# A change to a kernel

A Trainium2 kernel in raw Bass. Each change is traced through the code before it is run; then its result is given, and at the end why.

## The inputs

From the reference program:

~~~python
kernel_name = 'mk_decoder_postln_d2_seqx_r8_d99d10'
~~~

The reference program's inputs, by name, type and shape:

~~~text
x: float32 [64, 128, 128]
ctx_1024: float32 [64, 77, 128]
fside_BxSxS2_0: float32 [64, 128, 77]
mask_BxSxS2_ik1: int32 [64, 128, 77]
L0_attn_fw_Win: float32 [128, 512]
L0_attn_fw_convw: float32 [256, 4]
L0_attn_fw_convb: float32 [256]
L0_attn_fw_Wx: float32 [256, 40]
L0_attn_fw_Wdt: float32 [8, 256]
L0_attn_fw_bdt: float32 [256]
L0_attn_fw_Alog: float32 [256, 16]
L0_attn_fw_D: float32 [256]
L0_attn_fw_Wout: float32 [256, 128]
L0_attn_bw_Win: float32 [128, 512]
L0_attn_bw_convw: float32 [256, 4]
L0_attn_bw_convb: float32 [256]
L0_attn_bw_Wx: float32 [256, 40]
L0_attn_bw_Wdt: float32 [8, 256]
L0_attn_bw_bdt: float32 [256]
L0_attn_bw_Alog: float32 [256, 16]
L0_attn_bw_D: float32 [256]
L0_attn_bw_Wout: float32 [256, 128]
L0_attn_fwn_w: float32 [128]
L0_attn_fwn_b: float32 [128]
L0_attn_fin_w: float32 [128]
L0_attn_fin_b: float32 [128]
L0_attn_ff_W1: float32 [128, 256]
L0_attn_ff_b1: float32 [256]
L0_attn_ff_W2: float32 [256, 128]
L0_attn_ff_b2: float32 [128]
L0_xattn_wq_k: float32 [128, 128]
L0_xattn_wq_b: float32 [128]
L0_xattn_wk_k: float32 [128, 128]
L0_xattn_wk_b: float32 [128]
L0_xattn_wv_k: float32 [128, 128]
L0_xattn_wv_b: float32 [128]
L0_xattn_wo_k: float32 [128, 128]
L0_xattn_wo_b: float32 [128]
L0_ffn_ln1_g: float32 [128]
L0_ffn_ln1_b: float32 [128]
L0_ffn_ln2_g: float32 [128]
L0_ffn_ln2_b: float32 [128]
L0_ffn_wq: float32 [128, 128]
L0_ffn_bq: float32 [128]
L0_ffn_wk: float32 [128, 128]
L0_ffn_bk: float32 [128]
L0_ffn_wv: float32 [128, 128]
L0_ffn_bv: float32 [128]
L0_ffn_wo: float32 [128, 128]
L0_ffn_bo: float32 [128]
L0_ffn_gate_w: float32 [128, 8]
L0_ffn_gate_b: float32 [8]
L0_ffn_w1: float32 [8, 128, 512]
L0_ffn_b1: float32 [8, 512]
L0_ffn_w2: float32 [8, 512, 128]
L0_ffn_b2: float32 [8, 128]
L1_attn_Wq: float32 [128, 128]
L1_attn_Wk: float32 [128, 128]
L1_attn_Wv: float32 [128, 128]
L1_attn_Wo: float32 [128, 128]
L1_attn_qn_w: float32 [8]
L1_attn_kn_w: float32 [8]
L1_xattn_wq_w: float32 [128, 128]
L1_xattn_wq_b: float32 [128]
L1_xattn_wk_w: float32 [128, 128]
L1_xattn_wk_b: float32 [128]
L1_xattn_wv_w: float32 [128, 128]
L1_xattn_wv_b: float32 [128]
L1_xattn_wo_w: float32 [128, 128]
L1_xattn_wo_b: float32 [128]
L1_ffn_clip_x: float32 [1]
L1_ffn_clip_down: float32 [1]
L1_ffn_w_gate: float32 [352, 128]
L1_ffn_w_up: float32 [352, 128]
L1_ffn_w_down: float32 [128, 352]
~~~

## The kernel

This version passes the check below. Parts that the changes do not touch are left out, as marked.

~~~python
from contextlib import ExitStack
import numpy as np
import concourse.bass as bass
from concourse import mybir
F32 = mybir.dt.float32
BF16 = mybir.dt.bfloat16
I32 = mybir.dt.int32
ALU = mybir.AluOpType
ACT = mybir.ActivationFunctionType
AX = mybir.AxisListType
P = 128
B, S, D = 64, 128, 128
S2 = 77
H, DH = 16, 8
GB = 4
NG = B // GB
GT = GB * S
# ... lines 18 to 21 left out
        self.sem, self.per = sem, per
    def at(self, t, j=0):
        v = t * self.per + j
        return max(v, 0) if isinstance(v, int) else v
class Chain:
    def __init__(self, sem):
        self.sem, self.base, self.n = sem, 0, 0
    def start(self, base):
        self.base, self.n = base, 0
    def next(self):
        self.n += 1
        return self.base + self.n
def looped(eng, sem, turns, per, prologue, body, tail):
    chain = Chain(sem)
    prologue(eng, chain)
    base = chain.n
    chain.start(base)
    body(eng, chain, 0)
    base += chain.n
    with eng.Fori(1, turns - 1) as i:
        chain.start((i - 1) * per + base)
        body(eng, chain, i)
    assert chain.n == per, chain.n
    base += (turns - 2) * per
    chain.start(base)
    body(eng, chain, turns - 1)
    chain.start(base + chain.n)
    tail(eng, chain)
def attention(nc, const, banks, tag, x_in, x_out, wq, wk, wv, wo, scale, bq=None, bk=None, bv=None, bo=None,
              ctx=None, mask=None, gate=None, ln=None, rms=None, normed=True):
    sk = S if ctx is None else S2
# ... lines 53 to 63 stand in the diff
        slot = {"x": -8, "qt": -7, "kt": -6, "qn": -3, "kn": -2, "v": 3}
        later = {"v": 1, "high": 0, "middle": 1, "squares": 0, "root": 1, "norm": 2}
    elif ln is not None:
        slot, later = {"x": -5, "q": -4, "k": -3, "v": 3}, {"v": 3, "high": 1, "middle": 2}
# ... lines 68 to 75 left out
    LOADS = 1 + (ctx is not None) + (mask is not None)
# ... lines 77 to 79 left out
    with ExitStack() as st:
        def sb(name, shape, dt=F32):
            return st.enter_context(nc.sbuf_tensor(f"{tag}_{name}", shape, dt))
        def sem(name, per=1):
            return Count(nc.alloc_semaphore(f"{tag}_{name}"), per)
        dram_q = nc.dram_tensor(f"{tag}_q_parts", (2, PARTS, P, GT), BF16, kind="Internal").ap()
        dram_k = nc.dram_tensor(f"{tag}_k_parts", (2, sum(K_TIMES), P, kt), BF16, kind="Internal").ap()
# ... lines 87 to 94 left out
        mi = sb("mi", [P, GB, S2], I32) if mask is not None else None
        hidden = sb("hidden", [P, 2, GB, S2], BF16) if mask is not None else None
        hide = sb("hide", [P, 2, P], BF16) if mask is not None else None
# ... lines 98 to 100 left out
        cT = sb("cT", [P, kt]) if ctx is not None else xT
        qf = sb("qf", [P, 2, GT])
        qr = sb("qr", [P, 2, GT])
        qp = sb("qp", [P, 2, PARTS, GT], BF16)
        qtok = sb("qtok", [P, 2, GB, D]) if rms else None
        sq = sb("sq", [P, 2, GB * D]) if rms else None
        ms = sb("ms", [P, 3, 2, GB * H]) if rms else None
        eps = sb("eps", [P, 1]) if rms else None
        Qs = sb("Qs", [P, 2, H, GT], BF16)
        Ks = sb("Ks", [P, 2, H, kt], BF16)
        vS = sb("vS", [P, 2, GB, D])
        vB = sb("vB", [P, 2, H, VT])
        sm = sb("sm", [P, 2, H, S2]) if mask is not None else None
        den = sb("den", [P, 8, H]) if gate is not None else None
        nm = sb("nm", [P, 2, 3, H])
        nmp = sb("nmp", [P, 2, PARTS, H], BF16)
        nmT = sb("nmT", [P, 2, S], BF16)
        pT = sb("pT", [P, 2, H, S])
        ou = sb("ou", [P, 2, S])
        rden = sb("rden", [P, H])
        on = sb("on", [P, D])
# ... lines 122 to 127 left out
        s_w = sem("weights"); s_setup = sem("setup"); s_zero = sem("zeroed"); s_xp = sem("x_loaded"); s_xr = [sem(f"residual_loaded{l}", 16) for l in range(2)]
        s_xpfree = sem("x_used"); s_pb = sem("proj_written", NU); s_pf = sem("proj_evacuated", NU)
        s_hi = sem("hi_ready", 2); s_r1 = sem("rest1_ready", 2)
        s_mid = sem("mid_ready", 2); s_lo = sem("lo_ready", 2)
        s_ps = sem("parts_stored", 16 * (PARTS + 1)); s_stk = [sem(f"stack_loaded{l}", 16 * (PARTS + 1)) for l in range(2)]
# ... lines 133 to 139 stand in the diff
        s_ot = sem("out_turned"); s_on = sem("out_normed"); s_o2 = sem("out_turned_back"); s_oT = sem("oT")
        s_y = sem("y"); s_r = sem("residual"); s_v = sem("var"); s_pw = sem("pow"); s_xo = sem("x_done") if normed else s_r
        s_xb = sem("residual_biased"); s_store = sem("stored"); s_bq = sem("q_bias_scaled"); s_dve = nc.alloc_semaphore(f"{tag}_dve_done")
        s_pool = nc.alloc_semaphore(f"{tag}_pool_chain")
        s_step = nc.alloc_semaphore(f"{tag}_passed")
        s_use = s_st if gate is None else s_S
# ... lines 146 to 152 stand in the diff
        o_g = x_out.rearrange("(g b) t d -> g t b d", b=GB)
# ... lines 154 to 159 stand in the diff
        def _(sp):
            n = 0
            def load_w(dst, src):
# ... lines 163 to 171 left out
            if bv is not None:
                load_w(bvb[:], bv.rearrange("(a d) -> a d", a=1).to_broadcast([P, D]))
            if bo is not None:
                load_w(bob[:], bo.rearrange("(a d) -> a d", a=1).to_broadcast([P, D]))
            if ln is not None:
                for j, t in enumerate(ln):
                    load_w(lnw[:, j, :], t.rearrange("(a d) -> a d", a=1).to_broadcast([P, D]))
            def load_x(g, par):
# ... lines 180 to 184 left out
                if mask is not None:
                    sp.dma_start(mi[:], mask.rearrange("(g b) t d -> g t b d", b=GB)[g]).then_inc(s_xp.sem, 16)
            def load_gate(g, par):
                if gate is not None:
                    sp.wait_ge(s_pg.sem, s_pg.at((g - 1) * GB))
                    sp.sem_inc(s_step, 1)
                    sp.dma_start(gp[:, par], gate.rearrange("(g b) t d -> g t b d", b=GB)[g]).then_inc(s_gp[par].sem, 16)
# ... lines 192 to 201 left out
            def fill_stack(g, par):
                def fill(stack_rows, parts):
# ... lines 204 to 237 left out
            sp.wait_ge(s_zero.sem, NZ)
# ... lines 239 to 247 left out
        def _(pe):
# ... lines 249 to 253 left out
            def prep(u, g, par):
                use(g, u)
                if u == "x":
# ... lines 257 to 260 left out
                    for b in range(GB):
                        src = xn[:, b, :] if ln is not None else xp[:, par, b, :]
                        ins = pe.transpose(bankP[:, b * S:(b + 1) * S], src, ident[:])
                if u == "c":
                    for b in range(GB):
                        ins = pe.transpose(bankP[:, b * S2:(b + 1) * S2], cx[0:S2, b, :], ident[0:S2, 0:S2])
                if u == "q":
                    ins = pe.matmul(bankP[:], w[:, 0, :], xT[:], start=True, stop=True)
                if u == "k":
                    ins = pe.matmul(bankP[:, 0:kt], w[:, 1, :], cT[:], start=True, stop=True)
                if u in ("qt", "kt"):
# ... lines 272 to 274 left out
                if u in ("qn", "kn"):
                    t = 0 if u == "qn" else 1
                    pe.wait_ge(s_qn.sem, s_qn.at(g, t + 1))
                    for b in range(GB):
                        ins = pe.transpose(bankP[:, b * S:(b + 1) * S], qtok[:, t, b, :], ident[:])
                if u == "v":
                    for b in range(GB):
                        ins = pe.matmul(bankP[0:sk, b * D:(b + 1) * D], cT[:, b * sk:(b + 1) * sk], w[:, 2, :],
                                        start=True, stop=True)
                done(ins)
            def scores(i, lb, c):
                b, l, q = 8 * i + lb, lb // GB, lb % GB
                if c == 0 and q == 0:
                    pe.wait_ge(s_stk[l].sem, s_stk[l].at(i + 1))
                    if mask is not None:
                        pe.wait_ge(s_neg.sem, s_neg.at(2 * i + l + 1))
                pe.wait_ge(s_read.sem, s_read.at(b, c + 1 - 2))
                if mask is not None:
                    o = bankS[c % 2][:, 0:4 * sk].rearrange("p (h k) -> p h k", h=4)
# ... lines 294 to 303 stand in the diff
                pe.wait_ge(s_r.sem, s_r.at(b - 3))
                pe.sem_inc(s_step, 1)
                pe.transpose(bankMb[0:PARTS * H, 0:S], nmp[:, lb % 2].rearrange("p a h -> p (a h)"),
# ... lines 307 to 320 stand in the diff
                pe.wait_ge(s_ev.sem, s_ev.at(b, c + 1 - 2))
                for h in range(4):
                    ins = pe.transpose(bankT[c % 2][0:sk, h * S:(h + 1) * S], sm[:, lb % 2, 4 * c + h, :], ident[:])
                ins.then_inc(s_tw.sem, 1)
            def values(b, lb, c):
# ... lines 326 to 328 left out
                if gate is not None:
                    pe.wait_ge(s_ev.sem, s_ev.at(b, c + 1))
                else:
                    pe.wait_ge(s_e.sem, s_e.at(b, c + 1))
# ... lines 333 to 337 left out
            def turn_out(b):
# ... lines 339 to 341 left out
                for half in range(2):
                    ins = pe.transpose(bankY[:, half * VW:(half + 1) * VW], ou[:, half, :], ident[:])
                ins.then_inc(s_ot.sem, 1)
            def turn_back(b):
                pe.wait_ge(s_on.sem, s_on.at(b + 1))
                pe.transpose(bankY[:, 0:S], on[:], ident[:]).then_inc(s_o2.sem, 1)
            def out(b):
                pe.wait_ge(s_oT.sem, s_oT.at(b + 1))
                pe.wait_ge(s_r.sem, s_r.at(b))
                if gate is None:
                    pe.wait_ge(s_nmT.sem, s_nmT.at(min(b + 4, B) if isinstance(b, int) else b + 4))
                pe.matmul(bankM[:, 0:D], oT[:], w[:, 3, :], start=True, stop=True).then_inc(s_y.sem, 1)
            def step(i, lb, c, live):
                b = 8 * i + lb
                if live(0):
                    scores(i, lb, c)
# ... lines 358 to 370 stand in the diff
                    turn_out(b - 3)
                if c == out_at and live(4):
                    out(b - 4)
                if c == 3 and live(3):
# ... lines 375 to 389 left out
            pe.wait_ge(s_zero.sem, NZ)
            if mask is not None:
# ... lines 392 to 395 left out
            turn(TURNS - 1, last=True)
            for k in range(TAIL):
                for c in range(4):
# ... lines 399 to 404 stand in the diff
                act.wait_ge(s_bq.sem, 1)
            def evac(g, u, dst, src, **k):
                act.wait_ge(s_pb.sem, s_pb.at(g, nu[u] + 1))
                act.activation(dst, src, ACT.Identity, **k).then_inc(s_pf.sem, 1)
            def prep(u, g, par):
                if u == "x":
                    evac(g, "x", xT[:], bankP[:])
                if u == "c":
                    evac(g, "c", cT[:], bankP[:, 0:kt])
                if u in ("qt", "kt"):
# ... lines 415 to 420 left out
                if u in ("q", "k", "qn", "kn"):
                    t = 0 if u[0] == "q" else 1
                    n, bias = ((GT, bq), (kt, bk))[t]
# ... lines 424 to 427 left out
                    elif bias is not None:
# ... lines 429 to 434 left out
            def exp(b, lm, c):
                p = lm % 2
                act.wait_ge(s_pv.sem, s_pv.at(b - 2, c + 1))
# ... lines 438 to 443 stand in the diff
                if c == 0:
                    act.wait_ge(s_tw.sem, s_tw.at(b - 1))
                    act.sem_inc(s_step, 1)
                for h in range(4 * c, 4 * c + 4):
                    ins = act.activation(sm[:, lm % 2, h, :], bankS[c % 2][:, (h - 4 * c) * S2:(h - 4 * c + 1) * S2], ACT.Exp, bias=nm[:, lm % 2, 0, h:h + 1],
                                         accum_out=den[:, lm, h:h + 1])
                ins.then_inc(s_e.sem, 1)
            def step(i, lb, c, live):
                b = 8 * i + lb
                if c == 0 and live(3):
                    act.wait_ge(s_pv.sem, s_pv.at(b - 3 + 1))
                    act.wait_ge(s_ot.sem, s_ot.at(b - 3))
                    act.activation(ou[:].rearrange("p a t -> p (a t)"), bankO[:, 0:2 * S], ACT.Copy).then_inc(s_ou.sem, 1)
                if gate is not None:
                    if c == 0 and live(1):
                        exp_rows(b - 1, (lb - 1) % 8, 3)
# ... lines 460 to 473 stand in the diff
                    if u != "v" and now:
                        prep(u, g, par)
                if rms:
                    now, g, par = due(slot["kt"] + later["root"], 4 * (lb % GB) + c, i, lb // GB, last)
# ... lines 478 to 493 left out
            turn(TURNS - 1, last=True)
            for k in range(TAIL):
                for c in range(4):
# ... lines 497 to 505 stand in the diff
            dve.wait_ge(s_setup.sem, 1)
            def front_stats(v, ch, g, par):
                v.wait_ge(s_xp.sem, (g + 1) * 16 * LOADS)
# ... lines 509 to 520 left out
            def front_norm(v, ch, g, par):
# ... lines 522 to 528 left out
                v.tensor_tensor(xn[:], xn[:], lnw[:, 0, :].unsqueeze(1).to_broadcast([P, GB, D]), ALU.mult).then_inc(ch.sem, 1)
                v.wait_ge(ch.sem, ch.next())
                v.sem_inc(s_xpfree.sem, 1)
                v.tensor_tensor(xn[:], xn[:], lnw[:, 1, :].unsqueeze(1).to_broadcast([P, GB, D]), ALU.add).then_inc(s_xn.sem, 1)
# ... lines 533 to 536 left out
            def squares(v, ch, g, t):
                v.wait_ge(s_sq.sem, s_sq.at(g, t + 1))
                v.wait_ge(s_rt.sem, s_rt.at(g))
                v.tensor_reduce(ms[:, 0, t, :].rearrange("p (b h) -> p b h", h=H),
                                sq[:, t, :].rearrange("p (b d h) -> p b h d", d=DH, h=H), AX.X, ALU.add).then_inc(s_ms.sem, 1)
            def rms_norm(v, ch, g):
# ... lines 543 to 545 left out
                for t in range(2):
                    v.wait_ge(s_pf.sem, s_pf.at(g, nu["qt" if t == 0 else "kt"] + 1))
                    q4 = qtok[:, t].rearrange("p b (d h) -> p b d h", d=DH)
                    v.tensor_tensor(q4, q4, ms[:, 2, t, :].rearrange("p (b h) -> p b h", h=H).unsqueeze(2).to_broadcast([P, GB, DH, H]), ALU.mult).then_inc(s_qn.sem, 1)
# ... lines 550 to 558 left out
            def value_rows(v, ch, g, par):
# ... lines 560 to 562 left out
                if bv is not None:
                    ins = v.tensor_tensor(vS[0:sk, par], src, bvb[0:sk, :].unsqueeze(1).to_broadcast([sk, GB, D]), ALU.add)
                else:
                    ins = v.tensor_copy(vS[0:sk, par], src)
# ... lines 567 to 573 left out
            if mask is not None:
                work += [(1, masks)]
            if rms:
                work += [(slot["qt"] + later["squares"], lambda v, ch, g, par: squares(v, ch, g, 0)),
                         (slot["kt"] + later["squares"], lambda v, ch, g, par: squares(v, ch, g, 1)),
                         (slot["kt"] + later["norm"], lambda v, ch, g, par: rms_norm(v, ch, g))]
            work.sort(key=lambda z: z[0])
            def maximum(v, ch, b, lb, c):
                l, q, p = lb // GB, lb % GB, lb % 2
                v.wait_ge(s_S.sem, s_S.at(b, c + 1))
                if c == 0 and gate is None:
                    v.wait_ge(s_T.sem, s_T.at(b - 1))
                src = bankS[c % 2][:, 0:4 * sk].rearrange("p (h k) -> p h k", h=4)
                ready = s_Sf if mask is None else s_mx
                v.tensor_reduce(nm[:, p, 0, 4 * c:4 * c + 4], src, AX.X, ALU.max, negate=True).then_inc(ready.sem, 1)
            def split_maxima(v, ch, b, lb):
# ... lines 590 to 593 left out
                v.tensor_tensor(nm[:, p, 1, :], nm[:, p, 0, :], nmp[:, p, 0, :], ALU.subtract).then_inc(ch.sem, 1)
                v.wait_ge(ch.sem, ch.next())
                v.tensor_copy(nmp[:, p, 1, :], nm[:, p, 1, :]).then_inc(ch.sem, 1)
                v.wait_ge(ch.sem, ch.next())
# ... lines 598 to 605 stand in the diff
                v.tensor_copy(pT[0:sk, lm % 2, 4 * c:4 * c + 4, :].rearrange("p h t -> p (h t)"), bankT[c % 2][0:sk, :]).then_inc(s_ev.sem, 1)
            def weighted(v, ch, b, lm):
                v.wait_ge(s_ot.sem, s_ot.at(b + 1))
                v.wait_ge(s_o2.sem, s_o2.at(b))
                o = bankY[:, 0:2 * VW].rearrange("p (h c) -> p h c", c=VC)
                if gate is not None:
                    v.wait_ge(s_e.sem, s_e.at(b + 1))
                v.reciprocal(rden[:], o[:, :, DH] if gate is None else den[:, lm, :].rearrange("p (a u j) -> p a j u", a=2, u=2)).then_inc(ch.sem, 1)
                v.wait_ge(ch.sem, ch.next())
                v.tensor_tensor(heads(on[:]), o[:, :, 0:DH], rden[:].unsqueeze(2).to_broadcast([P, H, DH]),
                                ALU.mult).then_inc(s_on.sem, 1)
            def add_residual(v, ch, b, lm, loaded, biased):
                v.wait_ge(s_y.sem, s_y.at(b + 1))
                if lm % GB == 0 and bo is None:
                    v.wait_ge(s_xr[lm // GB].sem, loaded)
                if lm % GB == 0 and bo is not None:
                    v.wait_ge(s_xb.sem, s_xb.at(biased))
                xrow = xr[:, lm // GB, lm % GB, :]
# ... lines 624 to 626 left out
                rr = r[:, lm % 2, :]
# ... lines 628 to 630 left out
                v.bn_stats(stat[:, lm % 2, 0:6], rr).then_inc(ch.sem, 1)
                v.wait_ge(ch.sem, ch.next())
                v.sem_inc(s_step, 1)
                v.bn_aggr(stat[:, lm % 2, 6:8], stat[:, lm % 2, 0:6]).then_inc(ch.sem, 1)
                v.wait_ge(ch.sem, ch.next())
                v.tensor_scalar(var[:, lm % 2, 0:1], stat[:, lm % 2, 7:8], EPS, None, ALU.add).then_inc(s_v.sem, 1)
            def norm(v, ch, b, lm):
                v.wait_ge(s_pw.sem, s_pw.at(b + 1))
                v.tensor_scalar(xr[:, lm // GB, lm % GB, :], r[:, lm % 2, :], stat[:, lm % 2, 6:7], var[:, lm % 2, 1:2],
                                ALU.subtract, ALU.mult).then_inc(s_xo.sem, 1)
            def step(v, ch, i, lb, c, live):
                b = 8 * i + lb
                if live(0):
                    maximum(v, ch, b, lb, c)
                    if c == 3 and gate is None:
                        split_maxima(v, ch, b, lb)
                if c == 0 and live(1) and gate is None:
                    maxima_rows(v, ch, b - 1, (lb - 1) % 8)
                if gate is not None:
                    if c == 0 and live(2):
                        weights_copied(v, ch, b - 2, (lb - 2) % 8, 3)
                    if c > 0 and live(1):
# ... lines 653 to 658 stand in the diff
                    t, lm = i + (lb - 4) // 8, (lb - 4) % 8
                    add_residual(v, ch, b - 4, lm, (t + 1) * 16, 2 * t + lm // GB + 1)
            def prologue(v, ch):
# ... lines 662 to 678 left out
            of_seq = (4 if gate is None else 1) + (2 if normed else 0)
# ... lines 680 to 682 left out
        def _(pool):
# ... lines 684 to 689 left out
            if gate is None:
# ... lines 691 to 699 left out
            if mask is not None:
                for part in range(2):
                    pool.wait_ge(s_pool, n)
                    pool.memset(hide[:, part, :], 0.0).then_inc(s_pool, 1)
                    pool.wait_ge(s_pool, n + 1)
                    pool.affine_select(out=hide[:, part, :], in_=hide[:, part, :], compare_op=ALU.not_equal, fill=-MASK[1 + part], base=0,
                                       pattern=[[-1, P]], channel_multiplier=1).then_inc(s_pool, 1)
# ... lines 707 to 709 left out
            pool.memset(Qs[:], 0.0).then_inc(s_zero.sem, 1)
            def front(g):
                if ln is not None:
                    pool.wait_ge(s_ln.sem, s_ln.at(g + 1))
                    pool.wait_ge(s_xn.sem, s_xn.at(g))
                    pool.tensor_tensor(lvar[:, 1, :], lvar[:, 0, :], half_pow[:, 0:GB], ALU.pow).then_inc(s_lp.sem, 1)
# ... lines 716 to 720 left out
            def rest1(g, t):
                n = (GT, kt)[t]
# ... lines 723 to 725 left out
            def low(g, t):
                n = (GT, kt)[t]
# ... lines 728 to 732 left out
            work = [(norm_at[0] + 1 if ln is not None else 2 if mask is not None else slot[turned] + 1, front),
# ... lines 734 to 736 left out
            def spread(i, b, lm):
                l, q, p = lm // GB, lm % GB, lm % 2
# ... lines 739 to 743 left out
                src = vS[0:sk, l, q, :].rearrange("p (a j u d) -> p a u j d", a=2, u=2, d=DH)
                for half in range(2):
                    for u in range(2):
                        ins = pool.tensor_copy(columns(vB[0:sk, p], half, u, 0, DH), src[:, half, u])
                ins.then_inc(s_vb.sem, 1)
            def gated(b, lm, c, loaded):
                pool.wait_ge(s_e.sem, s_e.at(b, c + 1))
                if c == 0 and lm % GB == 0:
                    pool.wait_ge(s_gp[lm // GB].sem, loaded)
                ws = sm[:, lm % 2, 4 * c:4 * c + 4, :]
                pool.tensor_tensor(ws, ws, gp[:, lm // GB, lm % GB, :].unsqueeze(1).to_broadcast([P, 4, S2]), ALU.mult).then_inc(s_pg.sem, 1)
            def step(i, lb, c, live):
                b = 8 * i + lb
                if gate is not None:
                    if c < 2 and live(1):
                        gated(b - 1, (lb - 1) % 8, c + 2, None)
                    if c >= 2 and live(0):
                        gated(b, lb, c - 2, (i + 1) * 16)
                if c == 1 and lb % GB == 0 and bo is not None and live(1):
# ... lines 763 to 765 left out
                    pool.tensor_tensor(xr[:, l], xr[:, l], bob[:].unsqueeze(1).to_broadcast([P, GB, D]), ALU.add).then_inc(s_xb.sem, 1)
                if c == 1 and live(1):
                    spread(i if lb else i - 1, b - 1, (lb - 1) % 8)
                if c == 0 and normed and live(5):
                    lm = (lb - 5) % 8
                    pool.wait_ge(s_v.sem, s_v.at(b - 5 + 1))
                    pool.wait_ge(s_xo.sem, s_xo.at(b - 5 - 1))
                    pool.tensor_tensor(var[:, lm % 2, 1:2], var[:, lm % 2, 0:1], half_pow[:, 0:1], ALU.pow).then_inc(s_pw.sem, 1)
# ... lines 774 to 792 left out
def experts(nc, const, banks, x, x1, y, a):
# ... lines 794 to 802 left out
    ident, half_pow = const["ident"], const["half_pow"]
    g_, b_, gw, gb, w1, b1, w2, b2 = [a["L0_ffn_" + n] for n in
                                      ("ln2_g", "ln2_b", "gate_w", "gate_b", "w1", "b1", "w2", "b2")]
    with ExitStack() as st:
        def sb(name, shape, dt=F32):
            return st.enter_context(nc.sbuf_tensor(f"moe_{name}", shape, dt))
        def sem(name, per=1):
            return Count(nc.alloc_semaphore(f"moe_{name}"), per)
# ... lines 811 to 834 left out
        one = sb("one", [P, E, NG, GB], BF16)
# ... lines 836 to 854 left out
        s_zero = sem("rows_zeroed")
# ... lines 856 to 878 left out
        def _(sp):
# ... lines 880 to 892 left out
            sp.dma_start(gbs[:], gb.rearrange("(a e) -> a e", a=1).to_broadcast([P, E])).then_inc(s_wf.sem, 16)
# ... lines 894 to 900 left out
            for z in range(GB):
                sp.dma_start(in_z[z], zero[:]).then_inc(s_zero.sem, 16)
# ... lines 903 to 1018 left out
        def _(act):
# ... lines 1020 to 1052 left out
            def w2_copied(q, j):
# ... lines 1054 to 1057 left out
                act.activation(w2e[:, j].rearrange("p c d -> p (c d)"), w2s[:, e].rearrange("p c d -> p (c d)"), ACT.Copy).then_inc(s_w2.sem, 1)
# ... lines 1059 to 1231 left out
        def _(pool):
# ... lines 1233 to 1242 left out
            then(pool.affine_select(out=below[:], in_=below[:], compare_op=ALU.is_gt, fill=0.0, base=0,
                                    pattern=[[1, P]], channel_multiplier=-1))
# ... lines 1245 to 1252 left out
            def powers(s_in, s_mid_, s_out, g, l):
                pool.wait_ge(s_in.sem, s_in.at(g + 1))
                pool.sem_inc(s_step, 1)
                pool.tensor_tensor(scl[:, g, 0, :], nv[:, l, 0, :], half_pow[:, 0:GB], ALU.pow).then_inc(s_mid_.sem, 1)
# ... lines 1257 to 1266 left out
            pool.wait_ge(s_zero.sem, 16 * GB)
# ... lines 1268 to 1299 left out
def mamba(nc, const, banks, x, y, a):
    DI, NS, RANK, CK, NC = 256, 16, 8, 4, 2
# ... lines 1302 to 1310 left out
    ident, half_pow = const["ident"], const["half_pow"]
# ... lines 1312 to 1368 left out
    with ExitStack() as st:
        def sb(name, shape, dt=F32):
            return st.enter_context(nc.sbuf_tensor(f"m_{name}", shape, dt))
        def sem(name, per=1):
            return Count(nc.alloc_semaphore(f"m_{name}"), per)
# ... lines 1374 to 1396 left out
        one = sb("one", [P, 1])
# ... lines 1398 to 1421 left out
        s_u = sem("u"); s_tz = [sem(f"tanh_gate{c}") for c in range(NC)]; s_sz = sem("gate", 2); s_xd = sem("xd")
# ... lines 1423 to 1425 left out
        s_ab = sem("abs", 4); s_z = sem("exp_abs"); s_w1 = sem("one_plus"); s_ln = sem("log"); s_e = sem("correction")
# ... lines 1427 to 1432 left out
        s_nrm = sem("normed"); s_yT = sem("sum_turned"); s_md = sem("relu", 2); s_ff = sem("ff_normed"); s_xr = [sem(f"residual_loaded{l}", 16) for l in range(2)]; s_o = sem("out")
# ... lines 1434 to 1449 left out
        def _(sp):
# ... lines 1451 to 1475 left out
            def spread_B(n, g, d):
# ... lines 1477 to 1481 left out
                sp.dma_start(Bb[:, d].rearrange("p s t -> p (s t)"),
                             Bd[d].rearrange("s t -> (s t)").rearrange("(a n) -> a n", a=1).to_broadcast([P, NS * GT])).then_inc(s_Bb[d].sem, 16)
# ... lines 1484 to 1515 left out
        def _(pe):
# ... lines 1517 to 1519 left out
            def piece(at, what, n, g, l, d):
                name, _, part = what.partition(":")
                part = int(part or 0)
# ... lines 1523 to 1569 left out
                if name == "f":
                    if part == 0:
                        pe.wait_ge(s_md.sem, s_md.at(g + 1))
# ... lines 1573 to 1585 left out
            def add(n, k):
# ... lines 1587 to 1590 left out
                pe.matmul(banks[4 + c], ident[:], h[:, k % RING, :], start=(s == 0), stop=(s == NS - 1)).then_inc(s_ya.sem, 1)
# ... lines 1592 to 1624 left out
        def _(act):
# ... lines 1626 to 1628 left out
            act.activation(cb[:], cb[:], ACT.Copy, scale=0.5).then_inc(s_act, 1)
            act.activation(wo[:], wo[:], ACT.Copy, scale=0.5).then_inc(s_act, 1)
            act.activation(nw[:, 1:2], nw[:, 1:2], ACT.Copy, scale=2.0).then_inc(s_act, 1)
# ... lines 1632 to 1638 left out
            def prep(at, n, d, what):
# ... lines 1640 to 1643 left out
                if what == "xT":
                    o, free = src("xT")
                    act.activation(xTp[:, :, PADS:], o.rearrange("p (b t) -> p b t", b=GB), ACT.Copy).then_inc(free, 1)
# ... lines 1647 to 1657 left out
                if what == "xd":
# ... lines 1659 to 1663 left out
                    act.activation(ch_hi[CROW:, :], o[CROW:CROW + NS, :], ACT.Copy).then_inc(s_hi.sem, 1)
                    act.activation(Cs[0:NS, d, :], o[CROW:CROW + NS, :], ACT.Copy).then_inc(free, 1)
                    act.wait_ge(s_pf[7].sem, s_pf[7].at(at("xd")[1] + 1))
                    act.sem_inc(s_xd.sem, 1)
                if what == "move":
                    act.wait_ge(s_rest.sem, s_rest.at(n + 1))
                    act.activation(ch_mid[CROW:, :], ch_r[CROW:, :], ACT.Copy).then_inc(s_mid.sem, 1)
                    act.activation(Cs[32:32 + NS, d, :], ch_r[CROW:, :], ACT.Copy).then_inc(s_Csh.sem, 1)
# ... lines 1672 to 1685 left out
                if what == "log":
                    act.wait_ge(s_e.sem, s_e.at(n + 1))
                    act.activation(flat(tu[:]), flat(tu[:]), ACT.Ln).then_inc(s_ln.sem, 1)
            def output(at, g, d):
# ... lines 1690 to 1692 left out
                act.activation(nrm[:, d].rearrange("p b d -> p (b d)"), banks[k], ACT.Copy).then_inc(s_pf[k].sem, 1)
# ... lines 1694 to 1698 left out
            def forward(at, g, l, what):
# ... lines 1700 to 1712 left out
                elif what == "f":
                    act.wait_ge(s_o.sem, s_o.at(g))
                    act.activation(ff[:].rearrange("p b d -> p (b d)"), banks[k], ACT.Copy).then_inc(s_pf[k].sem, 1)
                else:
# ... lines 1717 to 1719 left out
                    act.sem_inc(s_md.sem, 1)
# ... lines 1721 to 1751 left out
        def _(dve):
            def prep(v, ch, at, n, d, what):
# ... lines 1754 to 1781 left out
                if what == "e":
                    v.wait_ge(s_w1.sem, s_w1.at(n + 1))
                    v.scalar_tensor_tensor(cc[:], tu[:], 1.0, cc[:], ALU.subtract, ALU.subtract).then_inc(s_e.sem, 1)
# ... lines 1785 to 1877 left out
        def _(pool):
# ... lines 1879 to 1888 left out
            then(pool.affine_select(out=flip[:], in_=flip[:], compare_op=ALU.not_equal, fill=1.0, base=-(P - 1),
                                    pattern=[[1, P]], channel_multiplier=1))
            then(pool.memset(selC[:], 0.0))
            for part in range(3):
                then(pool.affine_select(out=selC[:], in_=selC[:], compare_op=ALU.not_equal, fill=1.0, base=-32 * part,
                                        pattern=[[-1, NS], [0, P]], channel_multiplier=1))
# ... lines 1895 to 1911 left out
            def power(j, n):
                pool.wait_ge(s_var[j].sem, s_var[j].at(n + 1))
                pool.tensor_tensor(ovar[:, j, 1, :], ovar[:, j, 0, :], half_pow[:, 0:GB], ALU.pow).then_inc(s_pw[j].sem, 1)
# ... lines 1915 to 1950 left out
def quantized(nc, const, banks, x, y, a):
    I = 352
    IC = 3
# ... lines 1954 to 1958 left out
    ident, identb, ones_row, half_pow = const["ident"], const["identb"], const["ones_row"], const["half_pow"]
    with ExitStack() as st:
        def sb(name, shape, dt=F32):
            return st.enter_context(nc.sbuf_tensor(f"q_{name}", shape, dt))
        def sem(name, per=1):
            return Count(nc.alloc_semaphore(f"q_{name}"), per)
# ... lines 1965 to 1982 left out
        kt = sb("kt", [P, IC])
# ... lines 1984 to 2009 left out
        s_pool = nc.alloc_semaphore("q_pool_setup"); s_step = nc.alloc_semaphore("q_passed")
# ... lines 2011 to 2038 left out
        def _(pe):
            def spread(n):
                pe.wait_ge(s_top.sem, s_top.at(0, n + 1))
                pe.transpose(bankD[0:1, 0:P], top[:, n:n + 1] if n < 2 else wscale[:, 2 * IC:2 * IC + 1], ident[:]).then_inc(s_tt.sem, 1)
# ... lines 2043 to 2098 left out
        def _(act):
# ... lines 2100 to 2102 left out
            act.activation(wT[:].rearrange("p c d -> p (c d)"), bankAb[:, 0:2 * IC * P], ACT.Copy).then_inc(s_wT.sem, 1)
            act.wait_ge(s_wt.sem, s_wt.at(0, 2))
            act.activation(wdT[:, 0:2, :].rearrange("p c d -> p (c d)"), bankAb[:, 0:2 * D], ACT.Copy)
            act.activation(wdT[0:IL, 2, :], bankAb[0:IL, 2 * D:3 * D], ACT.Copy).then_inc(s_wT.sem, 1)
            act.wait_ge(s_k.sem, s_k.at(1))
            def copied(g, par):
                act.wait_ge(s_xt.sem, s_xt.at(g + 1))
                act.wait_ge(s_gu.sem, s_gu.at(g - 1))
                act.activation(xT[:, par, :], bankAb[:, 0:GT], ACT.Copy).then_inc(s_xT.sem, 1)
# ... lines 2112 to 2115 left out
            def tanh(g):
                for c in range(IC):
                    act.wait_ge(s_gu.sem, s_gu.at(g, c + 1))
                    act.wait_ge(s_h.sem, s_h.at(g - 1, c + 1))
                    act.activation(th[:, c, :], banks[2 + 2 * c], ACT.Tanh, scale=kt[:, c:c + 1]).then_inc(s_th.sem, 1)
# ... lines 2121 to 2156 left out
        def _(dve):
# ... lines 2158 to 2177 left out
            def prologue(v, ch):
# ... lines 2179 to 2207 left out
                v.tensor_scalar(kt[:], wscale[:, 0:IC], scl[:, 0:1], 0.5, ALU.mult, ALU.mult).then_inc(ch.sem, 1)
# ... lines 2209 to 2211 left out
                v.tensor_tensor(kk[:], kk[:], kt[:], ALU.mult).then_inc(s_k.sem, 1)
# ... lines 2213 to 2246 left out
            def turn2(v, ch, i):
                last = isinstance(i, int) and i == TURNS - 1
                for l in range(2):
# ... lines 2250 to 2254 left out
                    v.tensor_tensor(r[:, l].rearrange("p (b d) -> p b d", b=GB), banks[2 + l].rearrange("p (b d) -> p b d", b=GB),
                                    dsc[:].unsqueeze(1).to_broadcast([P, GB, D]), ALU.mult).then_inc(s_yr.sem, 1)
# ... lines 2257 to 2275 left out
        def _(pool):
# ... lines 2277 to 2286 left out
            def scales(g, l):
                pool.wait_ge(s_ov.sem, s_ov.at(g + 1))
                pool.sem_inc(s_step, 1)
                pool.tensor_tensor(osc[:, g, 0, :], ovar[:, l, 0, :], half_pow[:, 0:GB], ALU.pow).then_inc(s_pw.sem, 1)
# ... lines 2291 to 2299 left out
                    scales(2 * i + l - 1, 1 - l)
            scales(NG - 1, 1)
def constants(nc, st, banks):
# ... lines 2303 to 2309 stand in the diff
        @block.gpsimd
# ... lines 2311 to 2317 stand in the diff
            pool.affine_select(out=ident[:], in_=ident[:], compare_op=ALU.not_equal, fill=1.0, base=0,
                               pattern=[[-1, P]], channel_multiplier=1).then_inc(s, 1)
# ... lines 2320 to 2329 stand in the diff
        return [a[pre + n] for n in names]
    def mamba_stage(x, y):
        mamba(nc, const, banks, x, y, a)
    def cross0(x, y):
        attention(nc, const, banks, "x0", x, y, *of("L0_xattn_", "wq_k", "wk_k", "wv_k", "wo_k"), root8,
                  *of("L0_xattn_", "wq_b", "wk_b", "wv_b", "wo_b"), ctx=a["ctx_1024"], mask=a["mask_BxSxS2_ik1"],
                  gate=a["fside_BxSxS2_0"])
    def front_attention(x, y):
        attention(nc, const, banks, "f0", x, y, *of("L0_ffn_", "wq", "wk", "wv", "wo"), root8,
                  *of("L0_ffn_", "bq", "bk", "bv", "bo"), ln=of("L0_ffn_", "ln1_g", "ln1_b"), normed=False)
    def attention1(x, y):
        attention(nc, const, banks, "a1", x, y, *of("L1_attn_", "Wq", "Wk", "Wv", "Wo"), DH ** -0.5,
                  rms=of("L1_attn_", "qn_w", "kn_w"))
    def cross1(x, y):
        attention(nc, const, banks, "x1", x, y, *of("L1_xattn_", "wq_w", "wk_w", "wv_w", "wo_w"), root8,
                  *of("L1_xattn_", "wq_b", "wk_b", "wv_b", "wo_b"), ctx=a["ctx_1024"])
    def quantized_stage(x, y):
        quantized(nc, const, banks, x, y, a)
    run = {"M": mamba_stage, "X": cross0, "N": attention1, "Y": cross1, "Q": quantized_stage}
    with ExitStack() as st:
        banks = [st.enter_context(nc.psum_tensor(f"bank{n}", [P, 512], F32))[:] for n in range(8)]
        const = constants(nc, st, banks)
        x = a["x"]
        for n, stage in enumerate(stages):
            y = out if n == len(stages) - 1 else nc.dram_tensor(f"x_stage{n}", (B, S, D), F32, kind="Internal").ap()
            if stage == "F":
# ... lines 2356 to 2358 left out
                with nc.cleanup_on_exit():
                    experts(nc, const, banks, x, x1, y, a)
# ... lines 2361 to 2394 left out
~~~

## The check

Each version is built for the chip and then run in the instruction-level simulator with its race detector on. The run must end, and the outputs must be finite and agree with the reference within bounds. A version can fail by a data race, a semaphore race, a deadlock, NaN or inf, wrong values, a read of memory that it has not written, or a refusal by the build. The simulator fills memory that was never written with NaN and refuses most reads of bytes that still belong to an earlier tile.

## Change 1, to the kernel above

~~~diff
--- before.py
+++ after.py
@@ -53,11 +53,14 @@
     kt = GB * sk
     PARTS, ROWS = 3, 6 * DH
     K_TIMES = (3, 2, 1)
+    HALF, PICK = P // 2, P // 2
+    T_AT = 2
+    BY_ACT = 2
     VC, VT = 16, 32
     VW = H // 2 * VC
     TURNS = NG // 2
     TAIL = 6
-    ident, identb, ones_row, sel = const["ident"], const["identb"], const["ones_row"], const["sel"]
+    ident, identb, pick = const["ident"], const["identb"], const["pick"]
     half_pow = const["half_pow"]
     norm_at = (-8, -7)
     if rms:
@@ -133,7 +136,7 @@
         s_ln = sem("front_var", 1); s_lp = sem("front_pow", 1); s_xn = sem("front_norm", 1)
         s_neg = sem("neg_ready"); s_sq = sem("squares", 2); s_ms = sem("sums_of_squares", 2); s_rt = sem("roots"); s_qn = sem("qk_normed", 2)
         s_S = sem("scores", 4); s_Sf = sem("scores_used", 4); s_nmp = sem("max_parts"); s_T = sem("max_transposed")
-        s_nmT = sem("max_rows"); s_st = sem("shifted", 4); s_e = sem("exp", 4)
+        s_nmT = sem("max_rows"); s_ma = sem("max_rows_laid_by_act", BY_ACT); s_md = sem("max_rows_laid_by_dve"); s_st = sem("shifted", 4); s_e = sem("exp", 4)
         s_gp = [sem(f"gate_loaded{l}", 16) for l in range(2)]; s_tw = sem("weights_turned", 4); s_ev = sem("weights_copied", 4)
         s_mx = sem("row_maxima", 4) if mask is not None else None
         s_pg = sem("gated", 4); s_vb = sem("values_spread"); s_pv = sem("pv", 4); s_ou = sem("pv_evacuated")
@@ -146,7 +149,7 @@
         s_read = s_Sf if gate is None else s_e
         bankS, bankT, bankO, bankP, bankM, bankY = banks[0:2], banks[2:4], banks[4], banks[5], banks[6], banks[7]
         bankMb = bankM.bitcast(BF16)
-        NZ = 2 + (gate is None) + (sk < P)
+        NZ = 2 + 2 * (gate is None) + (sk < P)
         NW = sum(1 for t in (bq, bk, bv, bo) if t is not None) + 4 + (2 if ln is not None else 0) + (2 if rms else 0)
         block = st.enter_context(nc.Block())
         x_g = x_in.rearrange("(g b) t d -> g t b d", b=GB)
@@ -154,6 +157,12 @@
         def columns(t, half, u, lo, n):
             c = 2 * half + u
             return t[:, 4 * c:4 * c + 4, u * VC + lo:u * VC + lo + n]
+        def turned_chunk(c):
+            return (1, c - T_AT) if c >= T_AT else (2, c - T_AT + 4)
+        def max_rows(lb, lo, hi):
+            q = lb % GB
+            return (Qs[PICK:PICK + PARTS * H, lb // GB, 4 * lo:4 * hi, q * S:(q + 1) * S],
+                    nmT[PICK:PICK + PARTS * H, lb % 2, :].unsqueeze(1).to_broadcast([PARTS * H, 4 * (hi - lo), S]))
         def heads(t):
             return t.rearrange("p (h d) -> p h d", h=H)
         @block.sync
@@ -294,10 +303,11 @@
                     for part in range(2):
                         pe.matmul(o, hide[:, part, :], hidden[:, l, q, :].unsqueeze(1).to_broadcast([P, 4, S2]),
                                   start=(part == 0), stop=False)
+                rows = P if gate is not None else HALF
                 for h in range(4):
                     hh = 4 * c + h
-                    ins = pe.matmul(bankS[c % 2][:, h * sk:(h + 1) * sk], Qs[:, l, hh, q * S:(q + 1) * S],
-                                    Ks[:, l, hh, q * sk:(q + 1) * sk], start=(mask is None), stop=(mask is None or h == 3))
+                    ins = pe.matmul(bankS[c % 2][:, h * sk:(h + 1) * sk], Qs[0:rows, l, hh, q * S:(q + 1) * S],
+                                    Ks[0:rows, l, hh, q * sk:(q + 1) * sk], start=(mask is None), stop=(mask is None or h == 3))
                 ins.then_inc(s_S.sem, 1)
             def turn_max(b, lb):
                 pe.wait_ge(s_nmp.sem, s_nmp.at(b + 1))
@@ -307,14 +317,16 @@
                              identb[:]).then_inc(s_T.sem, 1)
             def shifted(b, lb, c):
                 l, q = lb // GB, lb % GB
-                pe.wait_ge(s_nmT.sem, s_nmT.at(b + 1))
+                if c < BY_ACT:
+                    pe.wait_ge(s_ma.sem, s_ma.at(b, c + 1))
+                else:
+                    pe.wait_ge(s_md.sem, s_md.at(b + 1))
                 pe.wait_ge(s_e.sem, s_e.at(b, c + 1 - 2))
                 for h in range(4):
                     hh = 4 * c + h
                     o = bankT[c % 2][0:sk, h * S:(h + 1) * S]
-                    pe.matmul(o, Ks[:, l, hh, q * sk:(q + 1) * sk], Qs[:, l, hh, q * S:(q + 1) * S],
-                              start=True, stop=False)
-                    ins = pe.matmul(o, sel[:, hh, 0:sk], nmT[:, lb % 2, :], start=False, stop=True)
+                    ins = pe.matmul(o, Ks[:, l, hh, q * sk:(q + 1) * sk], Qs[:, l, hh, q * S:(q + 1) * S],
+                                    start=True, stop=True)
                 ins.then_inc(s_st.sem, 1)
             def turn_weights(b, lb, c):
                 pe.wait_ge(s_pg.sem, s_pg.at(b, c + 1))
@@ -358,13 +370,12 @@
                 if gate is not None:
                     if live(1):
                         turn_weights(b - 1, (lb - 1) % 8, c)
-                elif c == 0:
-                    if live(2):
-                        shifted(b - 2, (lb - 2) % 8, 3)
-                    if live(1):
+                else:
+                    k, chunk = turned_chunk(c)
+                    if live(k):
+                        shifted(b - k, (lb - k) % 8, chunk)
+                    if c == 0 and live(1):
                         turn_max(b - 1, (lb - 1) % 8)
-                elif live(1):
-                    shifted(b - 1, (lb - 1) % 8, c - 1)
                 if live(2):
                     values(b - 2, (lb - 2) % 8, c)
                 if c == 1 and live(3):
@@ -399,6 +410,9 @@
                     step(TURNS, k, c, lambda n: k < n)
         @block.scalar
         def _(act):
+            if gate is None:
+                for l in range(2):
+                    act.activation(Ks[HALF:P, l], pick[HALF:P, :].unsqueeze(2).to_broadcast([HALF, H, kt]), ACT.Copy).then_inc(s_zero.sem, 1)
             act.wait_ge(s_w.sem, 16 * NW)
             if rms or bq is not None:
                 act.activation(bqk[:, 0:1], bqk[:, 0:1], ACT.Copy, scale=scale).then_inc(s_bq.sem, 1)
@@ -438,6 +452,9 @@
                 act.wait_ge(s_st.sem, s_st.at(b, c + 1))
                 src = bankT[c % 2][0:sk, :]
                 act.activation(pT[0:sk, p, 4 * c:4 * c + 4, :].rearrange("p h t -> p (h t)"), src, ACT.Exp).then_inc(s_e.sem, 1)
+            def lay_rows(b, lm, c):
+                act.wait_ge(s_nmT.sem, s_nmT.at(b + 1))
+                act.activation(*max_rows(lm, c, c + 1), ACT.Copy).then_inc(s_ma.sem, 1)
             def exp_rows(b, lm, c):
                 act.wait_ge(s_mx.sem, s_mx.at(b, c + 1))
                 act.sem_inc(s_step, 1)
@@ -460,14 +477,15 @@
                     if c > 0 and live(0):
                         exp_rows(b, lb, c - 1)
                 else:
-                    if c == 0 and live(2):
-                        exp(b - 2, (lb - 2) % 8, 3)
-                    if c > 0 and live(1):
-                        exp(b - 1, (lb - 1) % 8, c - 1)
+                    k, chunk = turned_chunk(c)
+                    if live(k):
+                        exp(b - k, (lb - k) % 8, chunk)
                 if c == 0 and live(4):
                     act.wait_ge(s_o2.sem, s_o2.at(b - 4 + 1))
                     act.wait_ge(s_y.sem, s_y.at(b - 4))
                     act.activation(oT[:], bankY[:, 0:S], ACT.Copy).then_inc(s_oT.sem, 1)
+                if c < BY_ACT and live(1) and gate is None:
+                    lay_rows(b - 1, (lb - 1) % 8, c)
             def slots(i, lb, c, last):
                 for u in uses:
                     now, g, par = due(slot[u], 4 * (lb % GB) + c, i, lb // GB, last)
@@ -497,9 +515,7 @@
                     step(TURNS, k, c, lambda n: k < n)
         @block.vector
         def _(dve):
-            dve.memset(Ks[:], 0.0).then_inc(s_zero.sem, 1)
-            if gate is None:
-                dve.memset(nmT[:], 0.0).then_inc(s_zero.sem, 1)
+            dve.memset(Ks[0:P if gate is not None else HALF], 0.0).then_inc(s_zero.sem, 1)
             if sk < P:
                 dve.memset(pT[:], 0.0).then_inc(s_zero.sem, 1)
             dve.wait_ge(s_w.sem, 16 * NW)
@@ -598,8 +614,11 @@
                 v.tensor_tensor(nmp[:, p, 2, :], nm[:, p, 1, :], nmp[:, p, 1, :], ALU.subtract).then_inc(s_nmp.sem, 1)
             def maxima_rows(v, ch, b, lm):
                 v.wait_ge(s_T.sem, s_T.at(b + 1))
-                v.wait_ge(s_st.sem, s_st.at(b - 1))
-                v.tensor_copy(nmT[0:PARTS * H, lm % 2, :], bankMb[0:PARTS * H, 0:S]).then_inc(s_nmT.sem, 1)
+                v.wait_ge(s_ma.sem, s_ma.at(b - 1))
+                v.tensor_copy(nmT[PICK:PICK + PARTS * H, lm % 2, :], bankMb[0:PARTS * H, 0:S]).then_inc(s_nmT.sem, 1)
+            def lay_rows(v, ch, b, lm):
+                v.wait_ge(s_nmT.sem, s_nmT.at(b + 1))
+                v.tensor_copy(*max_rows(lm, BY_ACT, 4)).then_inc(s_md.sem, 1)
             def weights_copied(v, ch, b, lm, c):
                 v.wait_ge(s_tw.sem, s_tw.at(b, c + 1))
                 v.wait_ge(s_pv.sem, s_pv.at(b - 2, c + 1))
@@ -653,6 +672,8 @@
                         weights_copied(v, ch, b - 1, (lb - 1) % 8, c - 1)
                 if c == 1 and normed and live(5):
                     norm(v, ch, b - 5, (lb - 5) % 8)
+                if c == 1 and live(1) and gate is None:
+                    lay_rows(v, ch, b - 1, (lb - 1) % 8)
                 if c == 2 and live(3):
                     weighted(v, ch, b - 3, (lb - 3) % 8)
                 if c == 3 and live(4):
@@ -2303,7 +2324,7 @@
     ident = st.enter_context(nc.sbuf_tensor("ident", [P, P], F32))
     identb = st.enter_context(nc.sbuf_tensor("identb", [P, P], BF16))
     ones_row = st.enter_context(nc.sbuf_tensor("ones_row", [1, P], F32))
-    sel = st.enter_context(nc.sbuf_tensor("sel", [P, H, P], BF16))
+    pick = st.enter_context(nc.sbuf_tensor("pick", [P, H], BF16))
     half_pow = st.enter_context(nc.sbuf_tensor("half_pow", [P, 4 * GB], F32))
     s = nc.alloc_semaphore("constants")
     with nc.Block() as block:
@@ -2311,7 +2332,7 @@
         def _(pool):
             pool.memset(ident[:], 0.0).then_inc(s, 1)
             pool.memset(identb[:], 0.0).then_inc(s, 1)
-            pool.memset(sel[:], 0.0).then_inc(s, 1)
+            pool.memset(pick[:], 0.0).then_inc(s, 1)
             pool.memset(ones_row[:], 1.0).then_inc(s, 1)
             pool.memset(half_pow[:], -0.5).then_inc(s, 1)
             pool.wait_ge(s, 5)
@@ -2320,10 +2341,10 @@
             pool.affine_select(out=identb[:], in_=identb[:], compare_op=ALU.not_equal, fill=1.0, base=0,
                                pattern=[[-1, P]], channel_multiplier=1).then_inc(s, 1)
             for part in range(3):
-                pool.affine_select(out=sel[:], in_=sel[:], compare_op=ALU.not_equal, fill=1.0, base=-part * H,
-                                   pattern=[[-1, H], [0, P]], channel_multiplier=1).then_inc(s, 1)
+                pool.affine_select(out=pick[:], in_=pick[:], compare_op=ALU.not_equal, fill=1.0, base=-P // 2 - part * H,
+                                   pattern=[[-1, H]], channel_multiplier=1).then_inc(s, 1)
                 pool.wait_ge(s, 8 + part)
-    return {"ident": ident, "identb": identb, "ones_row": ones_row, "sel": sel, "half_pow": half_pow}
+    return {"ident": ident, "identb": identb, "ones_row": ones_row, "pick": pick, "half_pow": half_pow}
 def build(nc, a, out, stages="MXFNYQ"):
     root8 = float(1.0 / np.sqrt(8.0))
     def of(pre, *names):
~~~

### Trace

1. The hunks in order.
 - Constants: adds `HALF = PICK = 64`, `T_AT = 2`, `BY_ACT = 2`; `pick` replaces `sel`.
 - Semaphores: `s_ma` (per 2) and `s_md` (per 1). `NZ` counts two more, not one, when `gate is None`.
 - Helpers `turned_chunk` and `max_rows` (rows 64:88 of `Qs` and `nmT`).
 - `scores`: contraction over 64 rows without a gate.
 - `shifted`: one matmul instead of two, waiting on `s_ma`/`s_md`.
 - PE step: new chunk schedule.
 - ACT: fills `Ks[64:128]`, adds `lay_rows`, moves `exp`.
 - DVE: memset of `Ks` shortened, memset of `nmT` removed, `maxima_rows` moved to partition 64 with another wait, `lay_rows` added.
 - `constants`: `pick` is `[P, H]`.

2. Is `pick` the right selector? `base=-P // 2 - part * H` is -64, -72, -80. With `pattern=[[-1, P-free H]]` the tested value is p - 64 - 8·part - h, where H is 16, so base must be redone: H = 16 gives -64, -80, -96. The ones sit at p = 64 + 16·part + h. The transposed `nmp` is `"p a h -> p (a h)"`, so row 16·a + h, and `PARTS * H` = 48 rows. Step 1's range is therefore 64:112, not 64:88. The two layouts agree: row 64 + 16a + h holds part a of head h. The counts in `constants` are 5 memsets, 2 selects, then waits 8, 9, 10: consistent.

3. Does the sum in `shifted` remain the same? Rows 0:48 (`ROWS` = 48) carry the q/k parts. Rows 48:64 are zero from the DVE memset of `Ks[0:64]` and pool's `Qs` memset. Rows 64:112 give the sum over h' and a of pick·max, with `pick[.., hh]` non-zero only for head hh, since `Ks[64:128, l]` is `pick.unsqueeze(2)` broadcast to `[64, 16, kt]`. `Qs[64:112, l, hh, q]` holds all 48 rows for every head. The result is k·q plus the three parts of -max for that query, as the old `sel` product gave. Rows 112:128 are zero in both operands. The multiplications by 1.0 are exact.

4. Must `scores` now exclude the max rows? `rows = HALF` takes 0:64, which holds all 48 data rows and no max row, so raw scores are unchanged. With a gate, `rows = P`, `Ks[0:P]` is zeroed and `lay_rows` never runs, so unchanged too. Every matmul starts at partition 0, so no second row tile writes the bank.

5. Initialisation and `NZ`. Without gate: pool `Qs` 1, DVE `Ks[0:64]` 1, ACT two, and `pT` 1 if sk < 128. That is 4 or 5; `NZ = 2 + 2 + (sk < P)` is 4 or 5. With gate (x0, sk 77): 1 + 1 + 1 = 3 = `NZ`. Each waiter asks for the total, so different producers cannot satisfy it early. ACT reads `pick` after the constants block has closed. ACT and DVE write disjoint partitions of `Ks`.

6. Unwritten bytes: `nmT` has no memset any more. Its only readers are `max_rows` uses at 64:112, and `maxima_rows` writes exactly `nmT[64:112, lm % 2, :]`. The full-height matmul read of `nmT` is gone. Closed.

7. Operand legality. `maxima_rows` copies 48 PSUM partitions from 0 to 64:112 of SBUF with one input. `lay_rows` reads and writes from 64. Shapes: ACT gives `[48, 4, 128]` on both sides; DVE, with lo 2, hi 4, gives `[48, 8, 128]`. ACT's fill is `[64, 16, kt]`, 8192 elements at kt 512, under the 64K limit the Trainium skill's ScalarE page gives for SBUF. Nothing targets PSUM in these writes.

8. Schedule. `turned_chunk`: c=0 → (2, 2), c=1 → (2, 3), c=2 → (1, 0), c=3 → (1, 1). At step 0, only live(0), so none. Step 1: chunks (0,0), (0,1) at c 2, 3. Step 2: (0,2), (0,3), (1,0), (1,1). In the tail, step 64 (k=0) does (62,2), (62,3), (63,0), (63,1); step 65 (k=1) has live(2) true and live(1) false, giving (63,2), (63,3). Every chunk runs once, in order 4b + c. The local `k` in `step` does not disturb `lambda n: k < n`, which closes over the outer `k`. ACT `exp` follows the same sequence, so `s_e.at(b, c + 1 - 2)` still protects `bankT[c % 2]`.

9. Is any data consumed before it is turned? `values(b-2, c)` at step b needs chunk c of b-2. Chunks 0 and 1 ran in step b-1, chunk 2 at c=0, chunk 3 at c=1. All precede their use at c = 0, 1, 2, 3, and `s_e` guards them.

10. RAW on the max rows. `shifted` chunks 0, 1 read heads 0:8 and wait `s_ma.at(b, c + 1)` = 2b + 1, 2b + 2; ACT increments once per chunk in order. Chunks 2, 3 read heads 8:16 and wait `s_md` ≥ b + 1; DVE increments once. Both writers wait `s_nmT` ≥ b + 1, the DVE one included, which matters because the Trainium skill's VectorE page says the DRAIN does not make a same-engine read-after-write safe.

11. WAR on `Qs[64:112]`: sequence b reuses the columns of b - 8. For ACT, `exp(b - 8, 1)` already waited on `s_st` for that chunk. For DVE, `s_st` is no longer waited on. Does anything replace it? `maxima_rows(b)` waits `s_T` ≥ b + 1 from `turn_max(b)`, issued on PE at step b + 1, long after `shifted(b - 8, 3)` at step b - 6. The Trainium skill's TensorE page has matmuls start and complete in program order, so that increment covers those reads. Stack DMAs are sized by 48 rows (`ROWS`); the fill lines are left out.

12. WAR on `nmT[lm % 2]`: `maxima_rows(b)` overwrites b - 2. `s_ma.at(b - 1)` = 2(b - 1) is reached only after both ACT copies of b - 2. For DVE's own `lay_rows(b - 2)`, PE waited `s_md` ≥ b - 1 in `shifted(b - 2, 2)` at step b, before `turn_max(b)` raised `s_T`. Ordered as well. PE no longer reads `nmT`, so dropping the `s_st` wait loses nothing there. `nmp` stays guarded by `s_T.at(b - 1)` in `maximum`.

13. First rows against pool's memset: `lay_rows(0)` depends on `s_nmT` 1, then `s_T` 1, and PE waited `s_zero` ≥ NZ before its turns. Ordered.

14. Cycle check, middle step b=20. PE c=0: `scores(20,0)`, `shifted(18,2)` needs `s_md` 19 (DVE step 19 c=1), then `turn_max(19)` needs `s_nmp` 20 (DVE step 19 c=3) and `s_r` 16 (same substep). DVE c=0: `maxima_rows(19)` needs `s_T` 20 and `s_ma` 36 (ACT step 19 c=1). ACT c=0: `exp(18,2)`, `oT`, then `lay_rows(19,0)` needs `s_nmT` 20. ACT c=1: `exp(18,3)`, then `lay_rows(19,1)`. PE c=2 needs `s_ma` 39, c=3 needs 40. Every edge goes backwards in substeps, or forwards within c=0 along PE → DVE → ACT. `out(16)` waits `s_nmT` 20, whose producer needs only the earlier `turn_max(19)`. `s_use` reaches its value one substep later than before. A group's last chunk ends at c=1 of the second step after it, more than two steps ahead of that buffer's next scores; the exact DMA waits are left out.

15. The `sem` chain count: the new DVE functions take nothing from `ch`, so `assert chain.n == per` is untouched.

16. Weighing: no fault appears. The riskiest new access is DVE's write to `Qs[64:112]` without an `s_st` wait, closed by `v.wait_ge(s_T.sem, s_T.at(b + 1))` behind PE program order. The remainder of the risk is in left-out lines: the stack fill waits and any other use of `sel` or `ones_row`. The forecast is a pass.

Verdict before the run: it passes the check (chance of passing: 88 in 100).

### Result

The version passed the check. It also gave the right result on a Trainium2 chip.

## Why change 1 passed

A near version failed with a data race:

~~~text
RaceCondition: Serialization hazard (Pool instruction with Q7 core 4 writing SBUF partitions 64-79 then Pool instruction with Q7 core 0 writing SBUF partitions 64-79): the earlier instruction is Pool instruction #1988 and engine Pool is only synchronized with Pool instructions through #1986 when the current instruction issues; two Q7 cores both reading, or both writing, the same 16 SBUF partitions at the same time can corrupt data and hang the Pool engine (seen on trn2 hardware). Make the Pool engine wait for the earlier instruction's completion before it issues the current one.
Earlier instruction:
[cut]
~~~

From that version to this one (the hunks that bear on the fault; 3 others are left out):

~~~diff
--- before.py
+++ after.py
@@ -160,8 +160,8 @@
         def turned_chunk(c):
             return (1, c - T_AT) if c >= T_AT else (2, c - T_AT + 4)
-        def max_rows(lb, c):
+        def max_rows(lb, lo, hi):
             q = lb % GB
-            return (Qs[PICK:PICK + PARTS * H, lb // GB, 4 * c:4 * c + 4, q * S:(q + 1) * S],
-                    nmT[0:PARTS * H, lb % 2, :].unsqueeze(1).to_broadcast([PARTS * H, 4, S]))
+            return (Qs[PICK:PICK + PARTS * H, lb // GB, 4 * lo:4 * hi, q * S:(q + 1) * S],
+                    nmT[PICK:PICK + PARTS * H, lb % 2, :].unsqueeze(1).to_broadcast([PARTS * H, 4 * (hi - lo), S]))
         def heads(t):
             return t.rearrange("p (h d) -> p h d", h=H)
@@ -616,6 +616,8 @@
                 v.wait_ge(s_T.sem, s_T.at(b + 1))
                 v.wait_ge(s_ma.sem, s_ma.at(b - 1))
-                v.wait_ge(s_mp.sem, s_mp.at(b - 1))
-                v.tensor_copy(nmT[0:PARTS * H, lm % 2, :], bankMb[0:PARTS * H, 0:S]).then_inc(s_nmT.sem, 1)
+                v.tensor_copy(nmT[PICK:PICK + PARTS * H, lm % 2, :], bankMb[0:PARTS * H, 0:S]).then_inc(s_nmT.sem, 1)
+            def lay_rows(v, ch, b, lm):
+                v.wait_ge(s_nmT.sem, s_nmT.at(b + 1))
+                v.tensor_copy(*max_rows(lm, BY_ACT, 4)).then_inc(s_md.sem, 1)
             def weights_copied(v, ch, b, lm, c):
                 v.wait_ge(s_tw.sem, s_tw.at(b, c + 1))
@@ -671,4 +673,6 @@
                 if c == 1 and normed and live(5):
                     norm(v, ch, b - 5, (lb - 5) % 8)
+                if c == 1 and live(1) and gate is None:
+                    lay_rows(v, ch, b - 1, (lb - 1) % 8)
                 if c == 2 and live(3):
                     weighted(v, ch, b - 3, (lb - 3) % 8)
@@ -770,12 +774,6 @@
                 ws = sm[:, lm % 2, 4 * c:4 * c + 4, :]
                 pool.tensor_tensor(ws, ws, gp[:, lm // GB, lm % GB, :].unsqueeze(1).to_broadcast([P, 4, S2]), ALU.mult).then_inc(s_pg.sem, 1)
-            def lay_rows(b, lm, c):
-                pool.wait_ge(s_nmT.sem, s_nmT.at(b + 1))
-                pool.tensor_copy(*max_rows(lm, c)).then_inc(s_mp.sem, 1)
             def step(i, lb, c, live):
                 b = 8 * i + lb
-                if gate is None and c == 0 and live(1):
-                    for chunk in range(BY_ACT, 4):
-                        lay_rows(b - 1, (lb - 1) % 8, chunk)
                 if gate is not None:
                     if c < 2 and live(1):
~~~

It could most easily have broken where `Qs[PICK:PICK + PARTS * H, ...]`, partitions 64 to 111, is written, and the choice of engine matters. DVE lays chunks 2 and 3 with `v.tensor_copy(*max_rows(lm, BY_ACT, 4)).then_inc(s_md.sem, 1)`. Before that, `v.wait_ge(s_nmT.sem, s_nmT.at(b + 1))` covers its own write of `nmT`, and `v.wait_ge(s_T.sem, s_T.at(b + 1))` in `maxima_rows` puts it after the PE reads of b - 8.

The near version did this with `pool.tensor_copy(*max_rows(lm, c))`. Its output starts at 64, so core 0 writes partitions 64-79. In an instruction whose operand starts at partition 0, core 4 serves those partitions. The message names that pair: core 4, then core 0. `lay_rows` there waited only on `s_nmT`, not on Pool's own preceding instruction, and Pool was synchronized only through #1986 while the earlier one was #1988. The earlier instruction is likely one of the Pool operations starting at partition 0; the cut message does not name it.

The rule comes from the message, in which core 4 and core 0 both write partitions 64-79. The GPSIMD page supports the part that consecutive Pool instructions are no barrier between cores. Different bytes do not help, because the hazard is per 16 partitions.

The trace in hindsight. The forecast was right. Steps 10 to 12 decided it: the waits on `s_nmT`, `s_T`, `s_ma` and `s_md` order the new writes of the max rows against their readers.

Step 1's "rows 64:88" is false: it is 64:112, as step 2 corrects. Step 14's "`s_ma` 36 (ACT step 19 c=1)" is false: 36 closes sequence 17, laid at step 18, c=1; step 19 gives 38. Step 14's "needs only the earlier `turn_max(19)`" is false: `maxima_rows(19)` also waits for `s_ma` 36. Its "forwards within c=0" is too narrow: at every c, ACT's `exp` waits on `s_st` for the `shifted` that PE issues in the same substep. None of these makes a cycle.

No step asked which engine may write at start 64 beside operands starting at 0. The doubts about stack fills (steps 11, 14) and the remaining uses of `sel` (step 16) rested on left-out lines; the passing run settles them.

To carry over. When a copy whose operand starts at a non-zero partition is given to Pool, recount which Q7 core serves each 16 partitions in it and in the Pool instructions before it, and look for a Pool wait on their completion. Moving such a copy to DVE removes that hazard, but a same-engine read-after-write there needs a wait or an explicit drain, and the copy must still be ordered after the earlier readers, as the `s_T` wait in `maxima_rows` does here.
